# A change to a kernel

A Trainium2 kernel in raw Bass. Each change is traced through the code before it is run; then its result is given, and at the end why.

## The inputs

From the reference program:

~~~python
kernel_name = 'mk_xattn_ffn_d2_seqx_r4_b32a1e'
~~~

The reference program's inputs, by name, type and shape:

~~~text
x: float32 [32, 128, 256]
ctx_1024: float32 [32, 128, 256]
mask_BxSxS2_ik1: int32 [32, 128, 128]
L0_ffn_w_gate: float32 [768, 256]
L0_ffn_w_up: float32 [768, 256]
L0_ffn_w_down: float32 [256, 768]
L1_xattn_Wq: float32 [256, 1024]
L1_xattn_bq: float32 [1024]
L1_xattn_Wk: float32 [256, 1024]
L1_xattn_bk: float32 [1024]
L1_xattn_Wv: float32 [256, 1024]
L1_xattn_bv: float32 [1024]
L1_xattn_Wo: float32 [1024, 256]
L1_xattn_bo: float32 [256]
L1_xattn_ln_gamma: float32 [256]
L1_xattn_ln_beta: float32 [256]
L1_ffn_W1: float32 [8, 256, 1024]
L1_ffn_b1: float32 [8, 1024]
L1_ffn_W2: float32 [8, 1024, 256]
L1_ffn_b2: float32 [8, 256]
L1_ffn_Wr: float32 [256, 8]
L1_ffn_br: float32 [8]
~~~

## The kernel

This version passes the check below. Parts that the changes do not touch are left out, as marked.

~~~python
from contextlib import ExitStack
from itertools import product
from math import prod
import concourse.bass as bass
from concourse import mybir
ALU = mybir.AluOpType
ACT = mybir.ActivationFunctionType
BF16 = mybir.dt.bfloat16
AX_X = mybir.AxisListType.X
F32 = mybir.dt.float32
F32R = mybir.dt.float32r
F16 = mybir.dt.float16
# ... lines 13 to 16 left out
P = 128
NB = 32
D = 256
# ... lines 20 to 22 left out
HB = 4
BANK = 512
EPS = 1e-5
NEG = -10000.0
PARTS = ((0, 0), (0, 1), (1, 0))
NE = 8
FE = 1024
UN = 4
def inside(b, first, last):
    return not isinstance(b, int) or first <= b <= last
# ... lines 33 to 35 left out
KD = 64
INNER_C = NH * KD
# ... lines 38 to 42 left out
def attention0(nc, ident, ident_loaded, eye, weights, yT, ymax, x, ctx, ctx_blocks, mask_t, x1_dram):
    HALF = NH // 2
# ... lines 45 to 47 left out
    with ExitStack() as ctx_stack:
        def sb(name, shape, dt=F32):
            return ctx_stack.enter_context(nc.sbuf_tensor("a_" + name, shape, dt))
        def psum(name, shape, dt=F32):
            return ctx_stack.enter_context(nc.psum_tensor("a_" + name, shape, dt))
        def sem(name):
            used.append(ctx_stack.enter_context(nc.semaphore("a_" + name)))
            return used[-1]
# ... lines 56 to 73 left out
        row_max = sb("row_max", [P, 2, HALF])
        shift = sb("shift", [P, HALF])
        prob = sb("prob", [P, 2, 2, HALF, P])
# ... lines 77 to 86 left out
        ps_score = psum("ps_score", [P, 2, HALF, P])
        ps_probT = psum("ps_probT", [P, 2, HB, P])
        ps_qy = psum("ps_qy", [P, 2, ND, P])
        ps_out = psum("ps_out", [P, BANK])
# ... lines 91 to 97 left out
        consts = sem("consts")
# ... lines 99 to 112 left out
        max_done = sem("max_done")
        shift_ready = sem("shift_ready")
# ... lines 115 to 130 left out
        COLS = FF * D // P
# ... lines 132 to 153 left out
                def load_keys(pair, slot):
                    for j in range(HALF):
                        rows = slice(HD0 * j, HD0 * (j + 1))
                        for_j = keys[rows, slot, :, j % 2, :, :]
                        sp.dma_start(for_j, ctx_blocks[pair, j]).then_inc(keys_loaded[slot], 16)
# ... lines 159 to 180 left out
                def step(b, u, pair):
                    if u % 2 == 1 and inside(b, 0, NB - 5):
                        sp.wait_ge(scores_done, b + 1)
                        load_keys(pair + 2, u // 2)
                    sp.wait_ge(x1_ready, b + 1)
                    sp.dma_start(x1_dram[b], x_sb[:, b, :]).then_inc(x1_stored, 16)
# ... lines 187 to 239 left out
                def residual(b, s):
                    pool.wait_ge(out_read, b + 1)
                    by_head = x_sb[:, b, :].rearrange("p (k q e) -> p q k e", k=ND, q=NQ)
                    pool.tensor_tensor(by_head, by_head, attn[:, s].rearrange("p (q k e) w -> p q k (e w)", q=NQ, k=ND),
                                       ALU.add).then_inc(x1_ready, 1)
                def inverse_deviation(b, s):
                    pool.wait_ge(mv1_done, b + 1)
                    pool.tensor_tensor(var1[:, s], mv1[:, s, 1:2], eps[:], ALU.add).then_inc(var1_done, 1)
                    pool.wait_ge(var1_done, b + 1)
                    pool.tensor_tensor(rstd1[:, s], var1[:, s], power[:, 0:1], ALU.pow).then_inc(rstd1_done, 1)
# ... lines 250 to 400 left out
                def divide(b, s):
                    dve.wait_ge(out_turned, b + 1)
                    dve.reciprocal(inv_sum[:, s, :].unsqueeze(2), out_heads[:, :, HD0:HD0 + 1]).then_inc(inv_done, 1)
                    dve.wait_ge(inv_done, b + 1)
                    dve.tensor_tensor(attn[:, s], out_heads[:, :, 0:HD0],
                                      inv_sum[:, s, :].unsqueeze(2).to_broadcast([P, NH, HD0]),
                                      ALU.mult).then_inc(out_read, 1)
# ... lines 408 to 547 left out
def feed_forward0(nc, ident, yT, ymax, upT, gateT, downT, w_gate, w_down, x1_dram, x2_dram, mv2, rstd2, b1T_dram, w2_dram,
# ... lines 549 to 553 left out
    COLS = NF * T
    UNIT = 2048
    NU = COLS // UNIT
    COLS_W = ND * FF // BLOCK
    used = []
    with ExitStack() as stack:
        def sb(name, shape, dt=F32):
            return stack.enter_context(nc.sbuf_tensor("b_" + name, shape, dt))
        def sem(name):
            used.append(stack.enter_context(nc.semaphore("b_" + name)))
            return used[-1]
# ... lines 565 to 617 left out
        consts = sem("consts")
# ... lines 619 to 631 left out
        max_done = sem("max_done")
# ... lines 633 to 674 left out
        Y, UP, GATE, SILU, INNER = range(5)
# ... lines 676 to 678 left out
        BLOCKS = KEY_BLKS
# ... lines 680 to 686 left out
        WK, CONTEXT, WV = 0, 2, 2 + NC
# ... lines 688 to 693 left out
        with nc.Block() as block:
# ... lines 695 to 816 left out
            def _(pe):
# ... lines 818 to 839 left out
                for m, factor in enumerate((up_parts, gate_parts)):
                    def chunk(c, s):
                        pe.wait_ge(y_ready, c + NC * m + 1)
                        for f in range(NF):
# ... lines 844 to 846 left out
                            first = isinstance(c, int) and (m, c) == (0, 0)
# ... lines 848 to 887 left out
                def key_block(n):
                    c, blk = divmod(n, BLOCKS)
# ... lines 890 to 919 left out
                def down(c, s):
                    first = c == 0
# ... lines 922 to 940 left out
            def _(act):
                def round_weights(wT, parts):
                    act.activation(parts[0][:], wT[:], ACT.Copy).then_inc(w_high, 1)
# ... lines 944 to 990 left out
                def quantise_silu(u):
                    if u >= 2:
                        act.wait_ge(inner_done, u - 1)
                    act.activation(quant[:, u % 2, :], act_flat[:, u * UNIT:(u + 1) * UNIT], ACT.Copy,
                                   scale=factors[:, SILU, 1, :]).then_inc(silu_quant, 1)
                def copy_block(n):
# ... lines 997 to 999 left out
                    if n < KEYS:
                        blk = n % BLOCKS
# ... lines 1002 to 1039 left out
                def high_inner(c, s):
                    if inside(c, 2, NC):
                        act.wait_ge(inner_ready, c - 2 + TILES)
                        act.activation(inner16[:, s], act_sb[:, :, bass.ds(c * CH, CH)], ACT.Copy,
                                       scale=factors[:, INNER, 1, :]).then_inc(inner_rounded, 1)
# ... lines 1045 to 1058 left out
            def _(dve):
# ... lines 1060 to 1064 left out
                def rest_of_weights(m, wT, parts):
                    dve.wait_ge(w_high, m + 1)
                    dve.tensor_tensor(parts[1][:], wT[:], parts[0][:].bitcast(F32), ALU.subtract).then_inc(w_ready, 1)
                def scale_of(n, maxima, unit):
                    dve.tensor_reduce(one[:, 0, :], maxima, AX_X, ALU.max).then_inc(part_max, 1)
                    scale, factor = factors[:, n, 0, :], factors[:, n, 1, :]
# ... lines 1071 to 1190 left out
                def times_up(u, s):
# ... lines 1192 to 1196 left out
                    dve.tensor_reduce(pmax[:, bass.ds(u, 1)], cols, AX_X, ALU.max, apply_absolute_value=True)\
                       .then_inc(max_done, 1)
# ... lines 1199 to 1211 left out
                dve.wait_ge(max_done, 2 * NF * NC + 2 * NU)
# ... lines 1213 to 1220 left out
                def residual(t, s):
                    dve.wait_ge(down_done, t + 1)
                    dve.wait_ge(x1_loaded[s], 16 * (t // 4 + 1 if isinstance(t, int) else turn[0] + 1))
                    if inside(t, 4, NB - 1):
                        dve.wait_ge(x2_stored[s], 16 * (t // 4 if isinstance(t, int) else turn[0]))
                    dve.scalar_tensor_tensor(x2_sb[:, s, :], ps[:, s, 0:D], factors[:, INNER, 0, :],
                                             x1_sb[:, s, :], ALU.mult, ALU.add).then_inc(x2_ready, 1)
# ... lines 1228 to 1230 left out
                def statistics(first, end):
                    dve.wait_ge(stats_done, end)
                    for t in range(first, end):
                        dve.bn_aggr(mv2[:, t, :], stats2[:, t, :]).then_inc(mv_done, 1)
                turn = [0]
                def chunk(c, s):
# ... lines 1237 to 1239 left out
                    for t in range(TILES):
                        residual(TILES * c + t, t)
                for t in range(TILES):
                    tok = slice(t * P, (t + 1) * P)
                    dve.tensor_scalar(inner16[:, 0, :, tok], act_sb[:, :, tok], factors[:, INNER, 1, :], None, ALU.mult)\
                       .then_inc(inner_rounded, 1)
                for t in range(TILES):
                    if t == 2:
                        dve.tensor_scalar(inner16[:, 1], act_sb[:, :, CH:2 * CH], factors[:, INNER, 1, :], None, ALU.mult)\
# ... lines 1249 to 1251 left out
                    dve.tensor_tensor(inner[:, 0, 1, :, tok], inner16[:, 0, :, tok], inner[:, 0, 0, :, tok].bitcast(F32),
                                      ALU.subtract).then_inc(inner_ready, 1)
                for c in range(2):
                    chunk(c, c)
                with dve.Fori(1, NC // 2 - 1) as i:
# ... lines 1257 to 1262 left out
    return used
def attention1(nc, ident, mv2, rstd2, logits, wq_raw, wq_address, w, keys_dram, values_dram, x2_dram, zx_dram, finished):
    BLKS = INNER_C // P
# ... lines 1266 to 1271 stand in the diff
        def psum(name, shape, dt=F32):
            return stack.enter_context(nc.psum_tensor("c_" + name, shape, dt))
# ... lines 1274 to 1281 stand in the diff
        wq = sb("wq", [P, 2, ND, INNER_C], F32R)
        wo = sb("wo", [P, 2, BLKS, D], F32R)
# ... lines 1284 to 1307 stand in the diff
        var_o = sb("var_o", [P, 2, 1])
        rstd_o = sb("rstd_o", [P, 2, 1])
        zx = sb("zx", [P, 4, 2 * D])
        z, x3 = zx[:, :, 0:D], zx[:, :, D:2 * D]
        stats_3 = sb("stats_3", [P, 2, 6])
        mv_3 = sb("mv_3", [P, 2, 2])
        var_3 = sb("var_3", [P, 2, 1])
        rstd_3 = sb("rstd_3", [P, 2, 1])
        zT = sb("zT", [P, 2, ND, P])
        ps_score = psum("ps_score", [P, 2, HB, P])
        ps_probT = psum("ps_probT", [P, 2, HB, P])
        ps_out = psum("ps_out", [P, HB, P])
        ps_proj = psum("ps_proj", [P, 2, BANK])
        ps_aux = psum("ps_aux", [P, BANK])
        w_loaded = [sem(f"w_loaded{s}") for s in range(2)]
        wr_loaded = sem("wr_loaded")
        w_rounded = sem("w_rounded")
        w_split = sem("w_split")
        xnT_rounded = sem("xnT_rounded")
# ... lines 1327 to 1337 stand in the diff
        xnT_done = sem("xnT_done")
        xnT_ready = sem("xnT_ready")
        proj_done = sem("proj_done")
# ... lines 1341 to 1347 stand in the diff
        probT_ready = sem("probT_ready")
        out_done = sem("out_done")
        inv_done = sem("inv_done")
# ... lines 1351 to 1365 stand in the diff
        mv_3_done = sem("mv_3_done")
        var_3_done = sem("var_3_done")
        rstd_3_done = sem("rstd_3_done")
        z_ready = sem("z_ready")
        zT_done = sem("zT_done")
# ... lines 1371 to 1414 stand in the diff
                def load_keys(pair, s):
# ... lines 1416 to 1432 stand in the diff
                run_steps(sp, step, 0)
                for s in range(4):
                    sp.wait_ge(zx_stored[s], 16 * NB // 4)
            @block.gpsimd
            def _(pool):
                pool.memset(power[:], -0.5).then_inc(consts, 1)
                pool.memset(eps[:], EPS).then_inc(consts, 1)
# ... lines 1440 to 1472 stand in the diff
                def scores(b, u, g, i):
                    s, tok = u // 2, slice((u % 2) * P, (u % 2 + 1) * P)
                    if g == 0 and u % 2 == 0:
                        pe.wait_ge(q_ready, BLKS // 2 * (b + 2))
                        pe.wait_ge(keys_loaded[s], 16 * (b // 4 + 1 if isinstance(b, int) else i + 1))
                    if inside(b, 1, NB) or g == 1:
                        pe.wait_ge(exp_done, NU * b + 2 * g)
                    for j, r in product(range(HB), range(2)):
                        blk, rows = HB * g + j, slice(r * KD, (r + 1) * KD)
                        last = pe.matmul(ps_score[:, r, j, :], qT[rows, s, blk, tok], kT[rows, s, blk, tok],
                                         start=True, stop=True)
                    last.then_inc(scores_done, 1)
                def transposes(b, n):
                    pe.wait_ge(prob_ready, NU * b + n + 1)
                    if inside(b, 1, NB) or n >= 2:
                        pe.wait_ge(probT_ready, NU * b + n - 1)
                    for j in range(HB):
                        last = pe.transpose(ps_probT[:, n % 2, j, :], prob[:, n, j, :], ident[:])
                    last.then_inc(probT_done, 1)
                def weighted(b, u, g):
                    pe.wait_ge(probT_ready, NU * b + 2 * g + 2)
                    if g == 0:
                        pe.wait_ge(values_loaded[u], 16 * (b // 4 + 1 if isinstance(b, int) else turn_of_loop[0] + 1))
                    if inside(b, 1, NB) or g >= 1:
                        pe.wait_ge(attnT_ready, 2 * b + g)
                    for j, r in product(range(HB), range(2)):
                        last = pe.matmul(ps_out[r * KD:(r + 1) * KD, j, :], values[u][:, 2 * (HB * g + j) + r, :],
                                         probT[:, 2 * g + r, j, :], start=True, stop=True)
                    last.then_inc(out_done, 1)
                def project(b, u, j, weights, src):
                    for h in range(2):
                        blk = HB * (u % 2) + 2 * j + h
                        for n, (k, (a, c)) in enumerate(product(range(ND), PARTS)):
                            last = pe.matmul(ps_proj[:, j, h * PT:(h + 1) * PT], weights[:, a, k, blk * P:(blk + 1) * P],
                                             src[:, c, k, :], start=(n == 0), stop=(n == ND * len(PARTS) - 1))
                    last.then_inc(proj_done, 1)
                def queries(b, u, j):
                    if inside(b, *projects):
                        if isinstance(b, int) and b == projects[0]:
                            pe.wait_ge(w_split, 1)
                        if j == 0 and u % 2 == 0:
                            pe.wait_ge(xnT_ready, b + 4)
                        if inside(b, -1, NB - 3):
                            pe.wait_ge(q_ready, 4 * (b + 1) + 2 * (j + 1))
                        project(b, u, j, wq, xnT[:, 1 - u // 2])
                def bank_after_logits(b):
                    pe.wait_ge(logits_read, b - 3)
                def logits_of(t):
                    if isinstance(t, int) and t == 0:
                        pe.wait_ge(wr_loaded, 16)
                    pe.wait_ge(zT_ready, t + 1)
# ... lines 1524 to 1556 stand in the diff
                        last = pe.transpose(ps_aux[:, k * P:(k + 1) * P], z[:, u, k * P:(k + 1) * P], ident[:])
                    last.then_inc(zT_done, 1)
                def bias_through_output():
# ... lines 1560 to 1614 stand in the diff
                    dve.reciprocal(inv_sum[:, n, :], row_sum[:, n, :]).then_inc(inv_done, 1)
                    dve.wait_ge(inv_done, m)
                    dve.tensor_tensor(prob[:, n], prob[:, n], inv_sum[:, n, :].unsqueeze(2).to_broadcast([P, HB, P]),
                                      ALU.mult).then_inc(prob_ready, 1)
                def split_x(b, u):
                    dve.wait_ge(xnT_rounded, b + 5)
                    tok = slice((u % 2) * P, (u % 2 + 1) * P)
                    dve.tensor_tensor(xnT[:, u // 2, 1, :, tok], ps_aux[:, 0:D].rearrange("p (k t) -> p k t", t=P),
                                      xnT[:, u // 2, 0, :, tok], ALU.subtract).then_inc(xnT_ready, 1)
                def split_attn(t, s, half):
                    dve.wait_ge(attnT_rounded, 2 * t + half + 1)
                    blks = slice(HB * half, HB * (half + 1))
                    dve.tensor_tensor(attnT[:, s, 1, blks, :], ps_out[:],
                                      attnT[:, s, 0, blks, :], ALU.subtract).then_inc(attnT_ready, 1)
                def rest_of_weights(m):
                    dve.wait_ge(w_rounded, m + 1)
                    high, low = ((wq, wo)[m][:, n].rearrange("p k n -> p (k n)") for n in range(2))
                    raw = w_raw[:, m % 2] if m else wq_raw[:].rearrange("p k n -> p (k n)")
                    dve.tensor_tensor(low, raw, high, ALU.subtract).then_inc(w_split, 1)
# ... lines 1634 to 1661 stand in the diff
                    dve.wait_ge(stats_3_done, t + 1)
                    dve.bn_aggr(mv_3[:, s, :], stats_3[:, s, :]).then_inc(mv_3_done, 1)
                def normalise_routed(t, u, i):
                    s = u % 2
# ... lines 1666 to 1724 stand in the diff
                        act.wait_ge(w_loaded[m % 2], 16 * ((m + 1) // 2))
                    raw = w_raw[:, m % 2] if m else wq_raw[:].rearrange("p k n -> p (k n)")
                    act.activation((wq, wo)[m][:, 0].rearrange("p k n -> p (k n)"), raw, ACT.Copy).then_inc(w_rounded, 1)
                def copy_probT(b, n):
                    m = NU * b + n + 1
# ... lines 1730 to 1733 left out
                def copy_queries(b, u, j):
                    if inside(b, *projects):
                        act.wait_ge(proj_done, 2 * (b + 2) + j + 1)
# ... lines 1737 to 1743 stand in the diff
                    if inside(b, 0, NB - 5):
                        act.wait_ge(proj_done, 2 * b)
                    act.activation(xnT[:, u // 2, 0, :, tok], ps_aux[:, 0:D].rearrange("p (k t) -> p k t", t=P),
                                   ACT.Copy).then_inc(xnT_rounded, 1)
                def copy_attn(t, s, half):
# ... lines 1749 to 1751 left out
                    act.activation(attnT[:, s, 0, HB * half:HB * (half + 1), :],
                                   ps_out[:], ACT.Copy).then_inc(attnT_rounded, 1)
# ... lines 1754 to 1792 stand in the diff
NS = 3
EARLY = 2
assert NT % NS == 0
def experts(nc, ident, logits, idle_dram, w, zx_dram, out):
    FB = FE // P
    TOKENS = NB * P
    with ExitStack() as stack:
        def sb(name, shape, dt=F32):
            return stack.enter_context(nc.sbuf_tensor("d_" + name, shape, dt))
        def psum(name, shape, dt=F32):
            return stack.enter_context(nc.psum_tensor("d_" + name, shape, dt))
        def sem(name):
            return stack.enter_context(nc.semaphore("d_" + name))
# ... lines 1806 to 1813 left out
        before = sb("before", [P, P], BF16)
# ... lines 1815 to 1818 left out
        def early(name, shape, dt=F32):
            tensor = nc.alloc_sbuf_tensor_at("d_" + name, shape, dt, offset=early_at[0])
            early_at[0] += prod(shape[1:]) * (2 if dt == BF16 else 4)
            return tensor
# ... lines 1823 to 1876 left out
        bias_loaded = sem("bias_loaded")
        consts = sem("consts")
# ... lines 1879 to 1908 left out
        def run_tiles(engine, step, last=NT - 1):
# ... lines 1910 to 1918 left out
        with nc.Block() as block:
# ... lines 1920 to 1935 left out
            def _(pool):
# ... lines 1937 to 1956 left out
                def copy_zx_ids(j, s, i):
                    uses = held(16 * i)
# ... lines 1959 to 1961 left out
                def copy_out_ids(j, s, i):
                    uses = held(16 * i)
# ... lines 1964 to 1966 left out
                def gather(j, s):
                    ready, back = held(j + 1), held(j - NS + 1)
# ... lines 1969 to 2066 left out
            def _(dve):
# ... lines 2068 to 2088 left out
                src, dst = tiles, tile_end
                for reach in (1, 2, 4):
# ... lines 2091 to 2093 left out
                    src, dst = dst, base if dst is tile_end else tile_end
# ... lines 2095 to 2126 left out
                def copy_z(j, s):
                    dve.wait_ge(z_turned, j + 1)
                    if inside(j, NS, NT - 1):
                        dve.wait_ge(h_done, 2 * (j - NS + 1))
                    dve.tensor_copy(zT[:, s], ps_zT[:, 0:D].rearrange("p (k t) -> p k t", t=P)).then_inc(zT_ready, 1)
# ... lines 2132 to 2147 left out
                def residual(j, s, i, e):
                    if inside(j, NS, NT - 1):
                        dve.wait_ge(out_stored[s], 16 * i)
                    dve.wait_ge(zx_gathered[s], 16 * (i + 1))
                    dve.tensor_tensor(res[:, s, :], zx[:, s, D:2 * D], other[:, e, :], ALU.add).then_inc(residual_taken, 1)
# ... lines 2153 to 2180 left out
            def _(act):
# ... lines 2182 to 2208 left out
                first = 0
# ... lines 2210 to 2219 left out
def cross_attention_network(nc, eye, x, ctx, ctx_blocks, ctx_t, mask_t, w_up, w_gate, w_down, w, experts_w, out):
    x1, x2 = (nc.dram_tensor(f"{name}_scratch", [NB, P, D], F32).ap() for name in ("x1", "x2"))
    zx = nc.dram_tensor("zx_scratch", [NB, P, 2 * D], F32).ap()
# ... lines 2223 to 2228 left out
        def sb(stack, name, shape):
            tensor = stack.enter_context(nc.sbuf_tensor(name, shape, F32))
            address[name] = nc.sbuf_base - prod(shape[1:]) * 4
            return tensor
        ident = sb(persistent, "ident", [P, P])
        mv2 = sb(persistent, "mv2", [P, NB, 2])
        rstd2 = sb(persistent, "rstd2", [P, NB])
# ... lines 2236 to 2302 left out
~~~

## The check

Each version is built for the chip and then run in the instruction-level simulator with its race detector on. The run must end, and the outputs must be finite and agree with the reference within bounds. A version can fail by a data race, a semaphore race, a deadlock, NaN or inf, wrong values, a read of memory that it has not written, or a refusal by the build. The simulator fills memory that was never written with NaN and refuses most reads of bytes that still belong to an earlier tile.

## Change 1, to the kernel above

~~~diff
--- before.py
+++ after.py
@@ -1266,6 +1266,7 @@
     PT = 2 * P
     NU = NH // HB
     FIRST, LAST = -4, NB + 3
+    RING = 8
     with ExitStack() as stack:
         def sb(name, shape, dt=F32):
             return stack.enter_context(nc.sbuf_tensor("c_" + name, shape, dt))
@@ -1274,8 +1275,7 @@
         def sem(name):
             return stack.enter_context(nc.semaphore("c_" + name))
         v = sb("v", [P, NH, KD])
-        x2_early = sb("x2_early", [P, 4, D])
-        x2_late = sb("x2_late", [P, 4, D])
+        x2 = sb("x2", [P, RING, D])
         assert nc.sbuf_base == wq_address
         w_raw = sb("w_raw", [P, 2, ND * INNER_C])
         prob, probT = (w_raw[:, n].rearrange("p (n h k) -> p n h k", n=NU, h=HB) for n in range(2))
@@ -1284,24 +1284,25 @@
         wr = sb("wr", [P, ND, NE])
         bq = sb("bq", [P, BLKS])
         bv = sb("bv", [P, BLKS])
-        bo = sb("bo", [P, D])
+        bo = sb("bo", [2, D])
+        bo_rest = sb("bo_rest", [2, D])
+        bo_parts = sb("bo_parts", [2, D], F32R)
+        two_ones = sb("two_ones", [2, P], F32R)
         gamma = sb("gamma", [P, D])
         beta = sb("beta", [P, D])
         br = sb("br", [P, NE])
         power = sb("power", [P, 1])
-        xn = sb("xn", [P, 2, D])
+        xn = sb("xn", [P, RING, D])
         xnT = sb("xnT", [P, 2, 2, ND, PT], F32R)
         qT = sb("qT", [P, 2, BLKS, PT])
         kT = sb("kT", [P, 2, BLKS, PT])
         v_more = sb("v_more", [P, 3, NH, KD])
         values = [v[:]] + [v_more[:, s] for s in range(3)]
-        row_max = sb("row_max", [P, NU, HB])
-        shift = sb("shift", [P, NU, HB])
+        neg_max = sb("neg_max", [P, NU, HB])
         row_sum = sb("row_sum", [P, NU, HB])
         inv_sum = sb("inv_sum", [P, NU, HB])
         attnT = sb("attnT", [P, 2, 2, BLKS, P], F32R)
         eps = sb("eps", [P, 1])
-        xn_bo = sb("xn_bo", [P, 2, D])
         proj = sb("proj", [P, 2, D])
         stats_o = sb("stats_o", [P, 2, 6])
         mv_o = sb("mv_o", [P, 2, 2])
@@ -1327,11 +1328,15 @@
         attnT_rounded = sem("attnT_rounded")
         bias_loaded = sem("bias_loaded")
         values_loaded = [sem(f"values_loaded{s}") for s in range(4)]
+        bq_scaled = sem("bq_scaled")
         bo_added = sem("bo_added")
+        bo_rounded = sem("bo_rounded")
+        bo_split = sem("bo_split")
+        bo_ready = sem("bo_ready")
+        ones_ready = sem("ones_ready")
         bias_turned = sem("bias_turned")
         keys_loaded = [sem(f"keys_loaded{s}") for s in range(2)]
-        early_loaded = [sem(f"early_loaded{s}") for s in range(4)]
-        late_loaded = [sem(f"late_loaded{s}") for s in range(4)]
+        x2_loaded = [sem(f"x2_loaded{s}") for s in range(RING)]
         zx_stored = [sem(f"zx_stored{s}") for s in range(4)]
         consts = sem("consts")
         xn_ready = sem("xn_ready")
@@ -1341,7 +1346,6 @@
         q_ready = sem("q_ready")
         scores_done = sem("scores_done")
         max_done = sem("max_done")
-        shift_ready = sem("shift_ready")
         prob_ready = sem("prob_ready")
         exp_done = sem("exp_done")
         probT_done = sem("probT_done")
@@ -1351,15 +1355,11 @@
         attnT_ready = sem("attnT_ready")
         output_done = sem("output_done")
         proj_ready = sem("proj_ready")
-        late_centred = sem("late_centred")
-        late_norm = sem("late_norm")
-        xn_bo_ready = sem("xn_bo_ready")
         x2_beta_ready = sem("x2_beta_ready")
         stats_o_done = sem("stats_o_done")
         mv_o_done = sem("mv_o_done")
         var_o_done = sem("var_o_done")
         rstd_o_done = sem("rstd_o_done")
-        normed_done = sem("normed_done")
         scaled_done = sem("scaled_done")
         x3_ready = sem("x3_ready")
         stats_3_done = sem("stats_3_done")
@@ -1371,44 +1371,45 @@
         zT_ready = sem("zT_ready")
         logits_done = sem("logits_done")
         logits_read = sem("logits_read")
-        N_BIAS = 6
+        N_BIAS = 7
         projects = (-2, NB - 3)
         split_at = {(-4, 0): 0, (-3, 1): 1}
         def uses(t, turn):
             return t // 4 + 1 if isinstance(t, int) else turn
         def run_steps(engine, step, first=FIRST, last=LAST):
-            for b in range(first, 8):
-                step(b, b % 4, None)
-            with engine.Fori(2, NB // 4 - 1) as i:
-                for u in range(4):
-                    step(4 * i + u, u, i)
-            for b in range(NB - 4, last + 1):
-                step(b, b % 4, None)
+            for b in range(first, RING):
+                step(b, b % RING, None)
+            with engine.Fori(1, NB // RING - 1) as i:
+                turn_of_ring[0] = i
+                for w in range(RING):
+                    step(RING * i + w, w, 2 * i + w // 4)
+            for b in range(NB - RING, last + 1):
+                step(b, b % RING, None)
+        def ring_uses(b, w, i, ahead):
+            if i is None:
+                return (b + ahead) // RING + 1
+            return turn_of_ring[0] + (w + ahead) // RING + 1
+        turn_of_ring = [None]
         with nc.Block() as block:
             @block.sync
             def _(sp):
-                def early(t, s):
-                    if inside(t, 4, NB - 1):
-                        sp.wait_ge(xn_ready, t - 3)
-                    sp.dma_start(x2_early[:, s, :], x2_dram[t]).then_inc(early_loaded[s], 16)
-                def late(t, s):
-                    if inside(t, 4, NB - 1):
-                        sp.wait_ge(x3_ready, t - 3)
-                    sp.dma_start(x2_late[:, s, :], x2_dram[t]).then_inc(late_loaded[s], 16)
+                def load_x2(t, w):
+                    if inside(t, RING, NB - 1):
+                        sp.wait_ge(x3_ready, t - RING + 1)
+                    sp.dma_start(x2[:, w, :], x2_dram[t]).then_inc(x2_loaded[w], 16)
                 def load_values(t, s):
                     if inside(t, 4, NB - 1):
                         sp.wait_ge(out_done, 2 * (t - 3))
                     sp.dma_start(values[s].rearrange("p h w -> p (h w)"), values_dram[t]).then_inc(values_loaded[s], 16)
-                def step(b, u, i):
-                    if inside(b, FIRST, NB - 5):
-                        early(b + 4, u)
-                    if inside(b, -2, NB - 3):
-                        late(b + 2, (u + 2) % 4)
+                def step(b, w, i):
+                    u = w % 4
+                    if inside(b, 2, NB - 7):
+                        load_x2(b + 6, (w + 6) % RING)
                     if inside(b, 2, NB - 3):
                         load_values(b + 2, (u + 2) % 4)
                     if u % 2 == 0 and inside(b, 2, NB - 3):
                         sp.wait_ge(scores_done, 2 * b)
-                        load_keys(b // 2 + 1 if isinstance(b, int) else 2 * i + u // 2 + 1, (u // 2 + 1) % 2)
+                        load_keys(b // 2 + 1 if isinstance(b, int) else 4 * turn_of_ring[0] + w // 2 + 1, (u // 2 + 1) % 2)
                     if inside(b, 4, NB + 3):
                         sp.wait_ge(z_ready, b - 3)
                         sp.dma_start(zx_dram[b - 4], zx[:, u, :]).then_inc(zx_stored[u], 16)
@@ -1416,17 +1417,22 @@
                     sp.dma_start(kT[:, s], keys_dram[pair]).then_inc(keys_loaded[s], 16)
                 def weights(m, name):
                     sp.dma_start(w_raw[:, m % 2], w[name].rearrange("p k n -> p (k n)")).then_inc(w_loaded[m % 2], 16)
-                for b in range(FIRST, 0):
-                    step(b, b % 4, None)
-                    if b == FIRST + 1:
-                        weights(1, "wo")
+                for t in range(2):
+                    load_x2(t, t)
                 sp.dma_start(bq[:], w["bq"]).then_inc(bias_loaded, 16)
+                load_keys(0, 0)
+                for t in range(2, 4):
+                    load_x2(t, t)
+                weights(1, "wo")
+                load_values(0, 0)
                 sp.dma_start(bv[:], w["bv"]).then_inc(bias_loaded, 16)
-                for dst, src in ((bo, w["bo"]), (gamma, w["gamma"]), (beta, w["beta"]), (br, w["br"])):
+                for row in range(2):
+                    sp.dma_start(bo[row:row + 1], w["bo"].partition_broadcast(1)).then_inc(bias_loaded, 16)
+                for dst, src in ((gamma, w["gamma"]), (beta, w["beta"]), (br, w["br"])):
                     sp.dma_start(dst[:], src.partition_broadcast(P)).then_inc(bias_loaded, 16)
                 sp.dma_start(wr[:], w["wr"]).then_inc(wr_loaded, 16)
-                load_keys(0, 0)
-                load_values(0, 0)
+                for t in range(4, RING):
+                    load_x2(t, t)
                 load_keys(1, 1)
                 for t in range(1, 4):
                     load_values(t, t)
@@ -1440,33 +1446,22 @@
                 for semaphore in finished:
                     pool.sem_clear(semaphore)
                 pool.wait_ge(consts, 2)
-                pool.wait_ge(bo_added, 1)
-                def residuals(t, u, i):
-                    s = u % 2
-                    pool.wait_ge(late_loaded[u], 16 * uses(t, None if i is None else i + 1))
-                    if inside(t, 2, NB - 1):
-                        pool.wait_ge(proj_ready, t - 1)
-                    pool.tensor_tensor(xn_bo[:, s, :], x2_late[:, u, :], mv2[:, t, 0:1].to_broadcast([P, D]),
-                                       ALU.subtract).then_inc(late_centred, 1)
-                    pool.wait_ge(late_centred, t + 1)
-                    pool.wait_ge(consts, 2)
-                    pool.tensor_tensor(xn_bo[:, s, :], xn_bo[:, s, :], rstd2[:, bass.ds(t, 1)].to_broadcast([P, D]),
-                                       ALU.mult).then_inc(late_norm, 1)
-                    pool.wait_ge(late_norm, t + 1)
-                    pool.tensor_tensor(xn_bo[:, s, :], xn_bo[:, s, :], bo[:], ALU.add).then_inc(xn_bo_ready, 1)
-                    pool.tensor_tensor(x2_late[:, u, :], x2_late[:, u, :], beta[:], ALU.add).then_inc(x2_beta_ready, 1)
+                pool.wait_ge(bias_loaded, 16 * N_BIAS)
+                def residual(t, w):
+                    pool.wait_ge(xn_ready, t + 1)
+                    pool.tensor_tensor(x2[:, w, :], x2[:, w, :], beta[:], ALU.add).then_inc(x2_beta_ready, 1)
                 def inverse_deviation(t, s, var, mv, rstd, mv_done, var_done, rstd_done):
                     pool.wait_ge(mv_done, t + 1)
                     pool.tensor_tensor(var[:, s], mv[:, s, 1:2], eps[:], ALU.add).then_inc(var_done, 1)
                     pool.wait_ge(var_done, t + 1)
                     pool.tensor_tensor(rstd[:, s], var[:, s], power[:], ALU.pow).then_inc(rstd_done, 1)
-                def step(b, u, i):
+                def step(b, w, i):
                     if inside(b, 0, NB - 1):
-                        residuals(b, u, i)
+                        residual(b, w)
                     if inside(b, 2, NB + 1):
-                        inverse_deviation(b - 2, u % 2, var_3, mv_3, rstd_3, mv_3_done, var_3_done, rstd_3_done)
+                        inverse_deviation(b - 2, w % 2, var_3, mv_3, rstd_3, mv_3_done, var_3_done, rstd_3_done)
                     if inside(b, 1, NB):
-                        inverse_deviation(b - 1, (u + 1) % 2, var_o, mv_o, rstd_o, mv_o_done, var_o_done, rstd_o_done)
+                        inverse_deviation(b - 1, (w + 1) % 2, var_o, mv_o, rstd_o, mv_o_done, var_o_done, rstd_o_done)
                 run_steps(pool, step, 0, NB + 1)
             @block.tensor
             def _(pe):
@@ -1524,33 +1519,37 @@
                     for k in range(ND):
                         last = pe.matmul(ps_aux[:, 0:NE], zT[:, 0, k, :], wr[:, k, :], start=(k == 0), stop=(k == ND - 1))
                     last.then_inc(logits_done, 1)
-                def turn_x(b, u):
-                    if inside(b, 4, NB - 5):
-                        bank_after_logits(b)
-                    elif inside(b, 2, 3):
+                def turn_x(b, w):
+                    if inside(b, 2, NB - 5):
                         pe.wait_ge(proj_ready, b - 1)
                     elif inside(b, FIRST + 1, 1):
                         pe.wait_ge(xnT_ready, b + 4)
                     pe.wait_ge(xn_ready, b + 5)
                     for k in range(ND):
-                        last = pe.transpose(ps_aux[:, k * P:(k + 1) * P], xn[:, u % 2, k * P:(k + 1) * P], ident[:])
+                        last = pe.transpose(ps_aux[:, k * P:(k + 1) * P], xn[:, (w + 4) % RING, k * P:(k + 1) * P], ident[:])
                     last.then_inc(xnT_done, 1)
                 def output(b, u):
                     t, s = b - 1, (u + 1) % 2
-                    if inside(b, FIRST, NB - 5):
+                    if inside(b, 4, NB):
+                        bank_after_logits(b)
+                    else:
                         pe.wait_ge(xnT_ready, b + 5)
-                    else:
-                        bank_after_logits(b)
-                    pe.wait_ge(attnT_ready, 2 * t + 2)
                     if isinstance(b, int) and b == 1:
                         pe.wait_ge(w_split, 2)
+                        pe.wait_ge(bo_ready, 1)
+                        pe.wait_ge(ones_ready, 1)
+                    pe.matmul(ps_aux[:, 0:D], two_ones[:], bo_parts[:], start=True, stop=False)
+                    pe.wait_ge(attnT_ready, 2 * t + 2)
                     for n, (blk, (a, c)) in enumerate(product(range(BLKS), PARTS)):
                         last = pe.matmul(ps_aux[:, 0:D], attnT[:, s, a, blk, :], wo[:, c, blk, :],
-                                         start=(n == 0), stop=(n == BLKS * len(PARTS) - 1))
+                                         start=False, stop=(n == BLKS * len(PARTS) - 1))
                     last.then_inc(output_done, 1)
                 def turn_z(b, u):
-                    pe.wait_ge(proj_ready, min(b - 1, NB) if isinstance(b, int) else b - 1)
-                    if not inside(b, FIRST, NB + 1):
+                    if inside(b, 4, NB - 5):
+                        pe.wait_ge(xnT_ready, b + 5)
+                    elif b <= NB + 1:
+                        pe.wait_ge(proj_ready, b - 1)
+                    else:
                         bank_after_logits(b - 1)
                     pe.wait_ge(z_ready, b - 3)
                     for k in range(ND):
@@ -1560,55 +1559,55 @@
                     pe.wait_ge(w_loaded[1], 16)
                     pe.wait_ge(bias_loaded, 16 * N_BIAS)
                     for blk in range(BLKS):
-                        last = pe.matmul(ps_out[:, 0:2, :], bv[:, blk:blk + 1].to_broadcast([P, P]), w_raw[:, 1, blk * D:(blk + 1) * D],
+                        last = pe.matmul(ps_out[0:2, 0:2, :], bv[:, blk:blk + 1].to_broadcast([P, 2]), w_raw[:, 1, blk * D:(blk + 1) * D],
                                          start=(blk == 0), stop=(blk == BLKS - 1))
                     last.then_inc(bias_turned, 1)
                 turn_of_loop = [None]
-                def step(b, u, i):
+                def step(b, w, i):
+                    u = w % 4
                     here, back = inside(b, 0, NB - 1), inside(b, 1, NB)
                     turn_of_loop[0] = i
-                    if isinstance(b, int) and b == projects[0]:
-                        bias_through_output()
                     if here:
                         scores(b, u, 0, i)
+                    if inside(b, FIRST, NB - 5):
+                        turn_x(b, w)
+                    if back:
+                        transposes(b - 1, 2)
+                        transposes(b - 1, 3)
                     queries(b, u, 0)
                     if inside(b, 4, NB + 3):
                         turn_z(b, u)
                     if back:
-                        transposes(b - 1, 2)
-                        transposes(b - 1, 3)
+                        weighted(b - 1, (u - 1) % 4, 1)
                     queries(b, u, 1)
                     if inside(b, 4, NB + 3):
                         logits_of(b - 4)
-                    if inside(b, FIRST, NB - 5):
-                        turn_x(b, u)
-                    if back:
-                        weighted(b - 1, (u - 1) % 4, 1)
                     if here:
                         scores(b, u, 1, i)
+                    if isinstance(b, int) and b == 0:
+                        bias_through_output()
+                    if here:
                         transposes(b, 0)
                         transposes(b, 1)
                     if back:
                         output(b, u)
                     if here:
+                        if isinstance(b, int) and b == 0:
+                            pe.wait_ge(bo_added, 1)
                         weighted(b, u, 0)
                 run_steps(pe, step)
             @block.vector
             def _(dve):
-                def normalise(t, u, i):
-                    s = u % 2
-                    dve.wait_ge(early_loaded[u], 16 * uses(t, None if i is None else i))
-                    if inside(t, 2, NB - 1):
-                        dve.wait_ge(xnT_done, t - 1)
-                    dve.tensor_scalar(xn[:, s, :], x2_early[:, u, :], mv2[:, t, 0:1], rstd2[:, bass.ds(t, 1)],
+                def normalise(t, w, uses_now):
+                    dve.wait_ge(x2_loaded[w], 16 * uses_now)
+                    if inside(t, RING, NB - 1):
+                        dve.wait_ge(xnT_done, t - RING + 1)
+                        dve.wait_ge(proj_ready, t - RING + 1)
+                    dve.tensor_scalar(xn[:, w, :], x2[:, w, :], mv2[:, t, 0:1], rstd2[:, bass.ds(t, 1)],
                                       ALU.subtract, ALU.mult).then_inc(xn_ready, 1)
                 def maxima(b, n):
-                    m = NU * b + n + 1
                     dve.wait_ge(scores_done, 2 * b + n // 2 + 1)
-                    dve.tensor_reduce(row_max[:, n, :], ps_score[:, n % 2], AX_X, ALU.max).then_inc(max_done, 1)
-                    dve.wait_ge(max_done, m)
-                    dve.tensor_scalar(shift[:, n, :], row_max[:, n, :], -float(KD) ** -0.5, None, ALU.mult)\
-                       .then_inc(shift_ready, 1)
+                    dve.tensor_reduce(neg_max[:, n, :], ps_score[:, n % 2], AX_X, ALU.max, negate=True).then_inc(max_done, 1)
                 def divide(b, n):
                     m = NU * b + n + 1
                     dve.wait_ge(exp_done, m)
@@ -1634,28 +1633,26 @@
                 def route(t):
                     dve.wait_ge(logits_done, t + 1)
                     dve.tensor_tensor(logits[:, t, :], ps_aux[:, 0:NE], br[:], ALU.add).then_inc(logits_read, 1)
-                def add_residual(t, s):
+                def add_residual(t, s, w):
                     dve.wait_ge(output_done, t + 1)
-                    dve.wait_ge(xn_bo_ready, t + 1)
-                    dve.tensor_tensor(proj[:, s, :], ps_aux[:, 0:D], xn_bo[:, s, :], ALU.add).then_inc(proj_ready, 1)
+                    dve.tensor_tensor(proj[:, s, :], ps_aux[:, 0:D], xn[:, w, :], ALU.add).then_inc(proj_ready, 1)
                 def output_statistics(t, s):
                     dve.wait_ge(proj_ready, t + 1)
                     dve.bn_stats(stats_o[:, s, :], proj[:, s, :]).then_inc(stats_o_done, 1)
                     dve.wait_ge(consts, 2)
                     dve.wait_ge(stats_o_done, t + 1)
                     dve.bn_aggr(mv_o[:, s, :], stats_o[:, s, :]).then_inc(mv_o_done, 1)
-                def normalise_output(t, u, i):
+                def normalise_output(t, u, w, i):
                     s = u % 2
+                    dve.scalar_tensor_tensor(proj[:, s, :], proj[:, s, :], mv_o[:, s, 0:1], gamma[:],
+                                             ALU.subtract, ALU.mult).then_inc(scaled_done, 1)
                     dve.wait_ge(rstd_o_done, t + 1)
-                    dve.tensor_scalar(proj[:, s, :], proj[:, s, :], mv_o[:, s, 0:1], rstd_o[:, s, :],
-                                      ALU.subtract, ALU.mult).then_inc(normed_done, 1)
-                    dve.wait_ge(normed_done, t + 1)
-                    dve.tensor_tensor(proj[:, s, :], proj[:, s, :], gamma[:], ALU.mult).then_inc(scaled_done, 1)
                     dve.wait_ge(scaled_done, t + 1)
                     dve.wait_ge(x2_beta_ready, t + 1)
                     if inside(t, 4, NB - 1):
                         dve.wait_ge(zx_stored[u], 16 * (uses(t, i) - 1))
-                    dve.tensor_tensor(x3[:, u, :], proj[:, s, :], x2_late[:, u, :], ALU.add).then_inc(x3_ready, 1)
+                    dve.scalar_tensor_tensor(x3[:, u, :], proj[:, s, :], rstd_o[:, s, :], x2[:, w, :],
+                                             ALU.mult, ALU.add).then_inc(x3_ready, 1)
                     dve.wait_ge(x3_ready, t + 1)
                     dve.bn_stats(stats_3[:, s, :], x3[:, u, :]).then_inc(stats_3_done, 1)
                     dve.wait_ge(consts, 2)
@@ -1666,59 +1663,75 @@
                     dve.wait_ge(rstd_3_done, t + 1)
                     dve.tensor_scalar(z[:, u, :], x3[:, u, :], mv_3[:, s, 0:1], rstd_3[:, s, :],
                                       ALU.subtract, ALU.mult).then_inc(z_ready, 1)
-                def step(b, u, i):
+                def bias_parts():
+                    dve.wait_ge(bias_turned, 1)
+                    dve.tensor_tensor(bo[:], bo[:], ps_out[0:2, 0:2, :].rearrange("p h k -> p (h k)"), ALU.add).then_inc(bo_added, 1)
+                    dve.wait_ge(bo_added, 1)
+                    dve.tensor_copy(bo_parts[:], bo[:]).then_inc(bo_rounded, 1)
+                    dve.wait_ge(bo_rounded, 1)
+                    dve.tensor_tensor(bo_rest[:], bo[:], bo_parts[:].bitcast(F32), ALU.subtract).then_inc(bo_split, 1)
+                    dve.wait_ge(bo_split, 1)
+                    dve.tensor_scalar(bo_rest[:], bo_rest[:], ident[0:2, 1:2], None, ALU.mult).then_inc(bo_split, 1)
+                    dve.wait_ge(bo_split, 2)
+                    dve.scalar_tensor_tensor(bo_parts[:], bo_parts[:].bitcast(F32), ident[0:2, 0:1], bo_rest[:],
+                                             ALU.mult, ALU.add).then_inc(bo_ready, 1)
+                def step(b, w, i):
+                    u = w % 4
                     turn = [None if i is None else (i + 1 if u >= k else i) for k in range(4)]
-                    if isinstance(b, int) and b == projects[0]:
-                        dve.wait_ge(bias_loaded, 16 * N_BIAS)
-                        dve.wait_ge(bias_turned, 1)
-                        dve.tensor_tensor(bo[:], bo[:], ps_out[:, 0:2, :].rearrange("p h k -> p (h k)"), ALU.add).then_inc(bo_added, 1)
-                    if inside(b, FIRST, NB - 5):
-                        normalise(b + 4, u, None if i is None else i + 2)
                     here, back = inside(b, 0, NB - 1), inside(b, 1, NB)
-                    if back:
-                        split_attn(b - 1, (u + 1) % 2, 0)
+                    if not inside(b, 0, LAST) and inside(b, FIRST, NB - 5):
+                        normalise(b + 4, (w + 4) % RING, 1)
                     if here:
                         maxima(b, 0)
                         maxima(b, 1)
-                    if inside(b, 2, NB + 1):
-                        normalise_output(b - 2, (u + 2) % 4, turn[2])
-                    if inside(b, 4, NB + 3):
-                        route(b - 4)
-                    if here:
-                        divide(b, 0)
-                        divide(b, 1)
+                    if back:
+                        split_attn(b - 1, (u + 1) % 2, 0)
                     if isinstance(b, int) and (b, 0) in split_at:
                         rest_of_weights(split_at[b, 0])
                     if inside(b, FIRST, NB - 5):
                         split_x(b, u)
+                    if isinstance(b, int) and (b, 1) in split_at:
+                        rest_of_weights(split_at[b, 1])
+                    if inside(b, 2, NB + 1):
+                        normalise_output(b - 2, (u + 2) % 4, (w - 2) % RING, turn[2])
+                    if here:
+                        divide(b, 0)
+                        divide(b, 1)
+                    if back:
+                        split_attn(b - 1, (u + 1) % 2, 1)
+                    if inside(b, 4, NB + 3):
+                        route(b - 4)
                     if inside(b, 3, NB + 2):
                         normalise_routed(b - 3, (u + 1) % 4, turn[3])
-                    if back:
-                        split_attn(b - 1, (u + 1) % 2, 1)
-                    if isinstance(b, int) and (b, 1) in split_at:
-                        rest_of_weights(split_at[b, 1])
                     if here:
                         maxima(b, 2)
                         maxima(b, 3)
+                    if isinstance(b, int) and b == 0:
+                        bias_parts()
+                    if here:
                         divide(b, 2)
+                    if inside(b, 0, NB - 6):
+                        normalise(b + 5, (w + 5) % RING, ring_uses(b, w, i, 5))
+                    if back:
+                        add_residual(b - 1, (u + 1) % 2, (w - 1) % RING)
+                    if here:
                         divide(b, 3)
                     if back:
-                        add_residual(b - 1, (u + 1) % 2)
-                    if isinstance(b, int) and (b, 3) in split_at:
-                        rest_of_weights(split_at[b, 3])
-                    if back:
                         output_statistics(b - 1, (u + 1) % 2)
+                dve.wait_ge(bias_loaded, 16)
+                dve.tensor_scalar(bq[:], bq[:], float(KD) ** -0.5, None, ALU.mult).then_inc(bq_scaled, 1)
+                dve.tensor_scalar(two_ones[:], ident[0:2, :], 0.0, 1.0, ALU.mult, ALU.add).then_inc(ones_ready, 1)
                 run_steps(dve, step)
             @block.scalar
             def _(act):
                 def exponentials(b, n):
                     m = NU * b + n + 1
-                    act.wait_ge(shift_ready, m)
+                    act.wait_ge(max_done, m)
                     if inside(b, 1, NB):
                         act.wait_ge(probT_done, m - NU)
                     for j in range(HB):
-                        last = act.activation(prob[:, n, j, :], ps_score[:, n % 2, j, :], ACT.Exp, scale=float(KD) ** -0.5,
-                                              bias=shift[:, n, j:j + 1], accum_out=row_sum[:, n, j:j + 1])
+                        last = act.activation(prob[:, n, j, :], ps_score[:, n % 2, j, :], ACT.Exp,
+                                              bias=neg_max[:, n, j:j + 1], accum_out=row_sum[:, n, j:j + 1])
                     last.then_inc(exp_done, 1)
                 def round_weights(m):
                     if m:
@@ -1737,7 +1750,7 @@
                         for h in range(2):
                             blk = HB * (u % 2) + 2 * j + h
                             act.activation(qT[:, 1 - u // 2, blk, :], ps_proj[:, j, h * PT:(h + 1) * PT], ACT.Identity,
-                                           bias=bq[:, blk:blk + 1]).then_inc(q_ready, 1)
+                                           scale=float(KD) ** -0.5, bias=bq[:, blk:blk + 1]).then_inc(q_ready, 1)
                 def copy_x(b, u):
                     act.wait_ge(xnT_done, b + 5)
                     tok = slice((u % 2) * P, (u % 2 + 1) * P)
@@ -1754,39 +1767,35 @@
                 def copy_z(t):
                     act.wait_ge(zT_done, t + 1)
                     act.activation(zT[:, 0], ps_aux[:, 0:D].rearrange("p (k t) -> p k t", t=P), ACT.Copy).then_inc(zT_ready, 1)
-                def step(b, u, i):
+                def step(b, w, i):
+                    u = w % 4
                     if isinstance(b, int) and b == projects[0]:
-                        act.wait_ge(bias_loaded, 16 * N_BIAS)
+                        act.wait_ge(bq_scaled, 1)
                     here, back = inside(b, 0, NB - 1), inside(b, 1, NB)
                     if back:
                         copy_attn(b - 1, (u + 1) % 2, 0)
+                    if inside(b, FIRST, NB - 5):
+                        copy_x(b, u)
                     if here:
                         exponentials(b, 0)
-                    if inside(b, 4, NB + 3):
-                        copy_z(b - 4)
-                    copy_queries(b, u, 0)
                     if back:
                         copy_probT(b - 1, 2)
                         copy_probT(b - 1, 3)
                     if here:
                         exponentials(b, 1)
-                    copy_queries(b, u, 1)
-                    if isinstance(b, int) and split_at.get((b, 0)):
-                        round_weights(split_at[b, 0])
-                    if inside(b, FIRST, NB - 5):
-                        copy_x(b, u)
+                    if inside(b, 4, NB + 3):
+                        copy_z(b - 4)
+                    copy_queries(b, u, 0)
                     if back:
                         copy_attn(b - 1, (u + 1) % 2, 1)
-                    if isinstance(b, int) and split_at.get((b, 1)):
-                        round_weights(split_at[b, 1])
+                    copy_queries(b, u, 1)
                     if here:
                         exponentials(b, 2)
-                    if here:
                         copy_probT(b, 0)
                         copy_probT(b, 1)
                         exponentials(b, 3)
-                    if isinstance(b, int) and split_at.get((b, 3)):
-                        round_weights(split_at[b, 3])
+                    if isinstance(b, int) and (b, 1) in split_at:
+                        round_weights(split_at[b, 1])
                 round_weights(0)
                 run_steps(act, step)
 NT = NB + NE - 1
~~~

### Trace

1. The hunks in order.
 - `RING = 8`. `x2 [P,8,D]` replaces `x2_early` and `x2_late`, and `xn` grows to 8 slots. `bo` shrinks to 2 rows and `bo_rest`, `bo_parts`, `two_ones` appear. `neg_max` replaces `row_max`/`shift`, and `xn_bo` goes.
 - Semaphores: `x2_loaded[8]`, `bq_scaled`, `bo_rounded`, `bo_split`, `bo_ready` and `ones_ready` are new. `shift_ready`, the `late_*` group and others go. `N_BIAS = 7`.
 - `run_steps` unrolls by 8, and `ring_uses` is new.
 - sync: `load_x2`, new order of the first loads.
 - gpsimd: only `residual` on x2 plus the deviations.
 - tensor: `turn_x`, `output` (bias by a matmul into ps_aux), `turn_z`, the bias moved to b = 0, new step order.
 - vector: `normalise` on the ring, `bias_parts`, fused output normalisation, new step order.
 - scalar: Exp without scale, queries scaled by 1/8, new step order.

2. Space and base. x2_early plus x2_late are 2·4·256·4 = 8192 bytes, and x2 is 8·256·4 = 8192. The `assert nc.sbuf_base == wq_address` therefore sees the same base. Later tensors grow: xn +6144, bo_rest, bo_parts and two_ones 2560, xn_bo -2048, the maxima -64 in payload. The total is not formed here; not all of the other allocations are printed.

3. Ring counts. `load_x2(b + 6)` runs for b = 2..25, giving t = 8..31; tiles 0..7 come first. It waits `x3_ready >= t-7`, which is the last reader of that x2 slot (tile t-8). The loop covers i = 1, 2 if the end is exclusive, i.e. b = 8..23, and the tail begins at 24, so no tile is lost. `ring_uses` at i = 1, w = 3 gives 1+1+1 = 3 for tile 16: loads of 0, 8 and 16 in slot 0, correct. The beta addition waits `xn_ready >= t+1`, after the read of x2 in `normalise`, provided the n-th increment belongs to tile n-1. That condition is tested in step 6.

4. Bias path. bias_loaded receives bq, bv, two rows of bo, gamma, beta, br: 7 DMAs, matching `N_BIAS`. The matmul `ps_out[0:2, 0:2, :]` reads w_raw slot 1, which is also probT. It precedes `transposes(0, 0)` on the PE, so `copy_probT(0, 0)` follows it. `bo_parts` becomes high part on row 0 and rest on row 1 through the two identity columns; `two_ones` sums them. Both operands of the opening matmul are F32R, start=True, and the rest accumulate with start=False. `weighted(0, 0, 0)` waits `bo_added`, so ps_out is read before it is overwritten. The arithmetic closes.

5. Does `dve.wait_ge(bias_loaded, 16)` cover bq alone? bq and then bv and others increment that semaphore, and no wait separates them on sync. The Trainium skill's DMA page says two DMAs in flight on one semaphore can fill the count before the first has landed. So this wait is exposed: bq may be read early. It is a possible fault, dependent on completion timing and on how same-queue DMAs are modelled. It stays open as a secondary suspicion.

6. Is every tile normalised? The first call is `if not inside(b, 0, LAST) and inside(b, FIRST, NB - 5): normalise(b + 4, ...)`. For b = -4, -3, -2, -1 it gives t = 0, 1, 2, 3. At b = 0, inside(0, 0, 35) is true, so the call is skipped. For a symbolic b, inside is true and the call is skipped too.
 The second call is `if inside(b, 0, NB - 6): normalise(b + 5, ...)`. At b = -1 it is false. At b = 0 it gives t = 5, and at b = 26 it gives t = 31. Tile 4 has no call: 4 + 27 = 31 increments of xn_ready against 32 tiles.

7. Do the engines reach b = 0? Steps -4..-1: DVE normalises t = 0..3, PE `turn_x(b)` waits `xn_ready >= b+5` = 1..4, ACT `copy_x` waits xnT_done 1..4, and DVE `split_x` waits xnT_rounded 1..4. All are met. Weights: ACT rounds weight 0 before its steps and weight 1 at b = -3. DVE takes (-4,0) and (-3,1) after the matching w_rounded. Queries at b = -2 and -1 each add 4 to q_ready, making 8. `scores(0, 0, 0)` waits `q_ready >= 4*(0+2)` = 8 and keys_loaded[0] >= 16, both met.

8. Step b = 0, engine by engine.
 - PE: scores group 0 gives scores_done = 1. `turn_x(0)` then waits `xnT_ready >= 4`, met, and `xn_ready >= 5`. xn_ready is 4.
 - DVE: `maxima(0, 0)` and `maxima(0, 1)` pass on scores_done 1. Next `split_x(0)` waits `xnT_rounded >= 5`.
 - ACT: its first work is `copy_x(0)`, which waits `xnT_done >= 5`.
 xnT_done 5 comes only from PE's `turn_x(0)`, and xnT_rounded 5 only from ACT's `copy_x(0)`. The fifth xn_ready is `normalise(5)`, which sits after `split_x(0)`, `divide` and `bias_parts` in DVE's own step 0.

9. Can another increment release it? xn_ready is incremented only in `normalise`. Pool's `residual(0..3)` only reads it, and sync increments only DMA semaphores. The ring is PE on xn_ready, DVE on xnT_rounded, ACT on xnT_done, and none moves. Had DVE not stood first, the fifth increment would have released a read of unwritten xn slot 4, but it never gets that far.

10. Remaining places, briefly. The xn slot reuse waits `proj_ready >= t-7`: at b = 3, t = 8 needs proj_ready 1, made at b = 1. Scaling q and bq both by 1/8 makes Exp without a scale right, and `negate=True` supplies the bias. `turn_z` evaluates `b <= NB + 1` only for integer b, since the symbolic case takes the first branch.

11. Weighing. The three-engine circle at b = 0 stands on every schedule, because tile 4 is never normalised before `split_x(0)`. The partial wait on bias_loaded comes earlier in time but is only a possible semaphore fault. The forecast is a deadlock in the first full step of this stage.

Verdict before the run: it deadlocks (chance of passing: 3 in 100).

### Result

The version failed with a semaphore race.

~~~text
SemaphoreRace: SP (I-7618) increments semaphore 231:c_bias_loaded from 16 to 32 and is not ordered after DVE (I-11609)'s wait for it >= 16, which can be met by SP (I-7612) (incremented it to 16) and also by this update: on hardware the wait may pass after either.
~~~

## Trying a fix

Step 5 found it: DVE's wait for `c_bias_loaded` >= 16 is met by I-7612 or I-7618; only the full count is safe. Step 6's missing tile 4 needs its call. `normalise_output` also reads `mv_o` before `rstd_o_done`; a wait on `mv_o_done` restores that order.

~~~diff
--- before.py
+++ after.py
@@ -1645,4 +1645,5 @@
                 def normalise_output(t, u, w, i):
                     s = u % 2
+                    dve.wait_ge(mv_o_done, t + 1)
                     dve.scalar_tensor_tensor(proj[:, s, :], proj[:, s, :], mv_o[:, s, 0:1], gamma[:],
                                              ALU.subtract, ALU.mult).then_inc(scaled_done, 1)
@@ -1711,5 +1712,5 @@
                     if here:
                         divide(b, 2)
-                    if inside(b, 0, NB - 6):
+                    if inside(b, -1, NB - 6):
                         normalise(b + 5, (w + 5) % RING, ring_uses(b, w, i, 5))
                     if back:
@@ -1719,5 +1720,5 @@
                     if back:
                         output_statistics(b - 1, (u + 1) % 2)
-                dve.wait_ge(bias_loaded, 16)
+                dve.wait_ge(bias_loaded, 16 * N_BIAS)
                 dve.tensor_scalar(bq[:], bq[:], float(KD) ** -0.5, None, ALU.mult).then_inc(bq_scaled, 1)
                 dve.tensor_scalar(two_ones[:], ident[0:2, :], 0.0, 1.0, ALU.mult, ALU.add).then_inc(ones_ready, 1)
~~~

The wait for 112 takes all seven increments, and the printed sync prologue issues them without waiting on DVE. At b = -1 the second call gives tile 4, slot 4 and use 1, after tile 3, so `xn_ready` is 5 before `turn_x(0)` and ends at 32. The `mv_o_done` wait names an earlier DVE increment, so it cannot close a circle. No semaphore or space is added. The risk left is a fault in the unrun steps or left-out lines. Chance of passing: 84 in 100.

The patched version passed the check.

The run confirms that the version patched with all three hunks passes; it was not run on a chip, and no hunk was tested alone. The patch cures the race but orders more than bq needs: DVE's first work, its early `normalise` calls included, now waits for all seven bias DMAs, so the overlap that loading bq first allowed is given up. A semaphore for bq alone, with `N_BIAS` one lower, would keep it.

## Why change 1 failed

The rule that decides it is on the Trainium skill's DMA page: two DMAs in flight on one semaphore can fill each other's count. A wait for part of the total is safe only if the increments it does not count are ordered after it, or after those it does count. On sync no printed line gives bv's increment either order.

Before the change these lines were protected by the total: DVE and ACT waited only for `16 * N_BIAS`.

The second fault has its own rule: a count that another engine waits for needs an increment that does not itself depend on that wait. Tile 4 had no `normalise` call, and the next increment of `xn_ready` stood behind `split_x(0)`. The race ended the run, so this deadlock rests on the code alone.

A chip can be harmed by the race: each of up to 16 engines adds its own +1, so early bv increments may stand in for a missing bq one, and the scaling reads stale bq. Actual stale data was not run.

The trace in hindsight. Step 11 went wrong. Step 5 had the right wait, the right partner and the right skill rule, yet left it as "a secondary suspicion", and step 11 called it "only a possible semaphore fault". Both treated the fault as one that depends on completion timing. The check names a semaphore race as a failure in itself, and the printed sync lines hold no wait between the bq and bv DMAs, neither on DVE nor for bq's own count, so the missing order is certain on every schedule. Both DMAs are issued before b = 0 can stall, as step 11 half saw with "earlier in time".

The circle in steps 6 to 9 recounts correctly, but that deadlock was not run. The patched version lacks it, since `inside(b, -1, NB - 6)` gives t = 4 at b = -1.

No step visited the read of `mv_o` in `normalise_output`, which the change moved above `dve.wait_ge(rstd_o_done, t + 1)`, leaving no printed wait there for `bn_aggr`'s result. The patched version adds one; the effect of its absence was not run.

To carry over. When a change adds a wait for part of a semaphore's total, list every DMA that increments it and look for an order that puts the uncounted increments after that wait, or after the increments that the wait counts. If there is none, count the semaphore race as certain and rank it ahead of a later deadlock.
